# A change to a kernel

A Trainium2 kernel in Tile. Each change is traced through the code before it is run; then its result is given, and at the end why.

## The inputs

The reference program's inputs, by name, type and shape:

~~~text
L0_attn_x: float32 [16, 256, 128]
L0_attn_ln_g: float32 [128]
L0_attn_ln_b: float32 [128]
L0_attn_w_qkv: float32 [1024, 128]
L0_attn_w_out: float32 [128, 512]
L0_ffn_router_w: float32 [128, 8]
L0_ffn_router_b: float32 [8]
L0_ffn_sw1: float32 [128, 256]
L0_ffn_sb1: float32 [256]
L0_ffn_sw2: float32 [256, 128]
L0_ffn_sb2: float32 [128]
L0_ffn_rw1: float32 [8, 128, 256]
L0_ffn_rb1: float32 [8, 256]
L0_ffn_rw2: float32 [8, 256, 128]
L0_ffn_rb2: float32 [8, 128]
L1_attn_ln_w: float32 [128]
L1_attn_ln_b: float32 [128]
L1_attn_uv_w: float32 [640, 128]
L1_attn_uv_b: float32 [640]
L1_attn_gamma: float32 [2, 128]
L1_attn_beta: float32 [2, 128]
L1_attn_w: float32 [127]
L1_attn_o_w: float32 [128, 256]
L1_attn_o_b: float32 [128]
L1_ffn_gate_w: float32 [32, 128]
L1_ffn_gate_bias: float32 [32]
L1_ffn_expert_gate: float32 [32, 64, 128]
L1_ffn_expert_up: float32 [32, 64, 128]
L1_ffn_expert_down: float32 [32, 128, 64]
L1_ffn_shared_gate: float32 [128, 128]
L1_ffn_shared_up: float32 [128, 128]
L1_ffn_shared_down: float32 [128, 128]
~~~

## The kernel

This version passes the check below.

~~~python
import math
from contextlib import ExitStack
import numpy as np
import concourse.bass as bass
import concourse.tile as tile
from concourse import mybir
from concourse.masks import make_identity
from concourse._compat import with_exitstack
F32 = mybir.dt.float32
I32 = mybir.dt.int32
U32 = mybir.dt.uint32
AF = mybir.ActivationFunctionType
ALU = mybir.AluOpType
AX = mybir.AxisListType
PSUM = bass.MemoryType.PSUM
P = 128
B, N, D = 16, 256, 128
T = B * N
G = 512
NG = T // G
NC = G // P
HEADS, DH = 8, 64
E0, H0 = 8, 256
E1, I1 = 32, 64
NGRP = 4
GE = E1 // NGRP
RT = 256
NT0 = 2 * T // RT + E0 - 1
W0 = 2 * H0 + 2
EPS = 1e-5
NEG = -3.4028234663852886e38
TAKEN = -(2.0 ** 127)
ROUTED = 2.5
VEC = {}
for _n, _k in (("ln_g", 1), ("ln_b", 1), ("sb1", 2), ("sb2", 1), ("ln_w1", 1), ("ln_b1", 1),
               ("ub", 2), ("bb", 1), ("bsb", 1), ("g", 2), ("gs", 2), ("be", 2), ("bes", 2), ("ob", 1)):
    VEC[_n] = (sum(k for _, k in VEC.values()), _k)
NVEC = sum(k for _, k in VEC.values())
@with_exitstack
def two_layers(ctx: ExitStack, tc: tile.TileContext, a: dict, out: bass.AP):
    nc = tc.nc
    x_d = a["x"]
    const = ctx.enter_context(tc.tile_pool(name="const", bufs=1))
    keep = ctx.enter_context(tc.tile_pool(name="keep", bufs=NG))
    small = ctx.enter_context(tc.tile_pool(name="small", bufs=4))
    ps = ctx.enter_context(tc.tile_pool(name="ps", bufs=1, space=PSUM))
    rows = ctx.enter_context(tc.tile_pool(name="rows", bufs=2, space=bass.MemoryType.DRAM))
    banks = {"s": 2, "t": 2, "o": 1, "mm": 3}
    turn = [["mm"], 0]
    def bank(tag, name):
        return ps.tile([P, G], F32, tag=tag, name=name, bufs=banks[tag])
    def mm_tile(name):
        tags, n = turn
        turn[1] += 1
        return bank(tags[n % len(tags)], name)
    def acc_tile(name):
        return bank("t", name)
    def load(name, shape, src=None, eng=None, pool=const):
        t = pool.tile(shape, F32, tag=name, name=name)
        (eng or nc.scalar).dma_start(out=t, in_=a[name] if src is None else src)
        return t
    xs = []
    for g in range(NG):
        xg = const.tile([P, NC, D], F32, tag=f"x{g}", name=f"x{g}")
        xs.append(xg)
    x_r = x_d.rearrange("(g c p) d -> g p c d", p=P, c=NC)
    nc.sync.dma_start(out=xs[0], in_=x_r[0])
    vec = load("vec", [P, NVEC])
    first = ExitStack()
    w_a = first.enter_context(tc.tile_pool(name="w_a", bufs=1))
    wv = load("wv", [P, 512], pool=w_a)
    wqk = load("wqk", [P, 512], pool=w_a)
    wqks = load("wqks", [P, 512], pool=w_a)
    cosq = load("cosq", [P, N], pool=w_a, eng=nc.sync)
    sinq = load("sinq", [P, N], pool=w_a, eng=nc.sync)
    cosk = load("cosk", [P, N], pool=w_a, eng=nc.sync)
    sink = load("sink", [P, N], pool=w_a, eng=nc.sync)
    mask = load("mask", [P, 2, N], pool=w_a, eng=nc.sync)
    wo = load("wo", [P, 4, D], pool=w_a)
    rtw = load("rtw", [P, E0])
    rtb = load("rtb", [P, NC, E0], src=a["rtb"].partition_broadcast(P))
    tie0 = load("tie0", [P, E0 * E0], src=a["tie0"].partition_broadcast(P))
    for g in range(1, NG):
        nc.sync.dma_start(out=xs[g], in_=x_r[g])
    upper = load("upper", [P, P])
    steps = load("steps", [P, T // RT], src=a["steps"].partition_broadcast(P))
    tiles = load("tiles", [P, NT0], src=a["tiles"].partition_broadcast(P))
    sw1 = load("sw1", [P, H0])
    sw2 = load("sw2", [P, 2, D])
    rb2 = load("rb2", [E0, D])
    gtw = load("gtw", [P, E1])
    gtb = load("gtb", [P, NC, E1], src=a["gtb"].partition_broadcast(P))
    tieg = load("tieg", [P, NGRP * NGRP], src=a["tieg"].partition_broadcast(P))
    def col(name, i=0):
        at = VEC[name][0] + i
        return vec[:, at : at + 1]
    ident = const.tile([P, P], F32, tag="ident", name="ident")
    make_identity(nc, ident)
    mhalf = const.tile([P, NC], F32, tag="mhalf", name="mhalf")
    nc.gpsimd.memset(mhalf, -0.5)
    ones = const.tile([P, P], F32, tag="ones", name="ones")
    nc.gpsimd.memset(ones, 1.0)
    xn_all = w_a.tile([P, NG * NC, D], F32, tag="xn_all", name="xn_all")
    r2_all = const.tile([P, NG, NC], F32, tag="r2_all", name="r2_all")
    rk_all = const.tile([P, NG * NC, E0], F32, tag="rk_all", name="rk_all")
    pr_all = const.tile([P, NG * NC, E0], F32, tag="pr_all", name="pr_all")
    w0_all = const.tile([P, NG * NC, E0], F32, tag="w0_all", name="w0_all")
    slot_w = const.tile([P, 2, NG * NC], F32, tag="slot_w", name="slot_w")
    slot_at = const.tile([P, 2, NG * NC], U32, tag="slot_at", name="slot_at")
    tile_off = const.tile([P, NT0], I32, tag="tile_off", name="tile_off")
    x_rows = rows.tile([NT0 * RT, D], F32, tag="x_rows", name="x_rows", bufs=1)
    y_rows = rows.tile([NT0 * RT, D], F32, tag="y_rows", name="y_rows", bufs=1)
    def normalise(dst, src, name):
        st = small.tile([P, NC, 6], F32, tag="bst", name=f"bst_{name}")
        mv = small.tile([P, NC, 2], F32, tag="bmv", name=f"bmv_{name}")
        for c in range(NC):
            nc.vector.bn_stats(out=st[:, c, :], in_=src[:, c, :])
        for c in range(NC):
            nc.vector.bn_aggr(out=mv[:, c, :], in_=st[:, c, :])
        ve = small.tile([P, NC], F32, tag="bve", name=f"bve_{name}")
        nc.vector.tensor_scalar(ve, mv[:, :, 1], EPS, None, ALU.add)
        rs = small.tile([P, NC], F32, tag="brs", name=f"brs_{name}")
        nc.gpsimd.tensor_tensor(rs, ve, mhalf, ALU.pow)
        for c in range(NC):
            nc.vector.tensor_scalar(
                dst[:, c, :], src[:, c, :], mv[:, c, 0:1], rs[:, c : c + 1], ALU.subtract, ALU.mult
            )
        return mv[:, :, 1], rs
    def again(r2, var, rs, name):
        ve = small.tile([P, NC], F32, tag="bve2", name=f"bve2_{name}")
        nc.vector.tensor_tensor(ve, rs, rs, ALU.mult)
        nc.vector.tensor_tensor(ve, ve, var, ALU.mult)
        nc.vector.tensor_scalar(ve, ve, EPS, None, ALU.add)
        nc.gpsimd.tensor_tensor(r2, ve, mhalf, ALU.pow)
    def scaled(dst, src, r2):
        for c in range(NC):
            nc.vector.tensor_scalar(dst[:, c, :], src[:, c, :], r2[:, c : c + 1], None, ALU.mult)
    def transposed(src, name):
        t = mm_tile(name)
        for c in range(NC):
            nc.tensor.transpose(t[:, c * P : (c + 1) * P], src[:, c, :], ident)
        return t
    def weights_transposed(w, n, pool, name):
        t = mm_tile(f"{name}_ps")
        for c in range(NC):
            nc.tensor.transpose(t[:n, c * P : (c + 1) * P], w[:, c, :], ident)
        s = pool.tile([n, G], F32, tag=name, name=name)
        nc.vector.tensor_copy(s, t[:n, :])
        return s
    def stored(wT, n, name):
        d = rows.tile([n, G], F32, tag=f"rows{n}", name=f"rows_{name}")
        nc.sync.dma_start(out=d, in_=wT)
        return d
    def before(rank, v, tie, n, name):
        v_o = v.unsqueeze(2).to_broadcast([P, NC, n, n])
        v_i = v.unsqueeze(3).to_broadcast([P, NC, n, n])
        gt = small.tile([P, NC, n, n], F32, tag=f"gt{n}", name=f"gt_{name}", bufs=2)
        eq = small.tile([P, NC, n, n], F32, tag=f"eq{n}", name=f"eq_{name}", bufs=2)
        nc.vector.tensor_tensor(gt, v_o, v_i, ALU.is_gt)
        nc.vector.tensor_tensor(eq, v_o, v_i, ALU.is_equal)
        nc.vector.tensor_tensor(
            eq.rearrange("p c i j -> p c (i j)"),
            eq.rearrange("p c i j -> p c (i j)"),
            tie.unsqueeze(1).to_broadcast([P, NC, n * n]),
            ALU.mult,
        )
        nc.vector.tensor_tensor(gt, gt, eq, ALU.add)
        nc.vector.tensor_reduce(rank, gt, AX.X, ALU.add)
    def route0(g, xnT):
        ps_r = mm_tile(f"rt_{g}")
        ps_r = ps_r[:, : NC * E0].rearrange("p (c e) -> p c e", e=E0)
        for c in range(NC):
            nc.tensor.matmul(ps_r[:, c, :], xnT[:, c * P : (c + 1) * P], rtw, start=True, stop=True)
        yield
        lg = small.tile([P, NC, E0], F32, tag="lg", name=f"lg_{g}")
        nc.vector.tensor_tensor(lg, ps_r, rtb, ALU.add)
        mx = small.tile([P, NC], F32, tag="rmx", name=f"rmx_{g}")
        nc.vector.tensor_reduce(mx, lg, AX.X, ALU.max)
        nc.vector.tensor_tensor(lg, lg, mx.unsqueeze(2).to_broadcast([P, NC, E0]), ALU.subtract)
        pr = pr_all[:, g * NC : (g + 1) * NC, :]
        nc.scalar.activation(pr, lg, AF.Exp)
        yield
        sm = small.tile([P, NC], F32, tag="rsm", name=f"rsm_{g}")
        nc.vector.tensor_reduce(sm, pr, AX.X, ALU.add)
        nc.vector.reciprocal(sm, sm)
        nc.vector.tensor_tensor(pr, pr, sm.unsqueeze(2).to_broadcast([P, NC, E0]), ALU.mult)
        before(rk_all[:, g * NC : (g + 1) * NC, :], pr, tie0, E0, f"r0_{g}")
        yield
    scattered = []
    def places0(wk):
        nch = NG * NC
        fl = lambda t: t.rearrange("p n e -> p (n e)")
        top, sel = (wk.tile([P, nch, E0], F32, tag=f"m{i}", name=f"m{i}", bufs=1) for i in range(2))
        nc.vector.tensor_scalar(fl(sel), fl(rk_all), 2.0, None, ALU.is_lt)
        nc.vector.tensor_scalar(fl(top), fl(rk_all), 0.0, None, ALU.is_equal)
        nc.vector.tensor_tensor(fl(w0_all), fl(sel), fl(pr_all), ALU.mult)
        yield
        acc = sel
        for i in range(5):
            k = 1 << i
            nxt = wk.tile([P, nch, E0], F32, tag=f"cum{i % 2}", name=f"cum{i}", bufs=1)
            nc.vector.tensor_copy(nxt[:, :k, :], acc[:, :k, :])
            nc.vector.tensor_tensor(nxt[:, k:, :], acc[:, k:, :], acc[:, : nch - k, :], ALU.add)
            acc = nxt
            if i == 2:
                yield
        ex = wk.tile([P, nch, E0], F32, tag="ex", name="ex", bufs=1)
        nc.vector.tensor_tensor(ex, acc, sel, ALU.subtract)
        pos_ps = mm_tile("pos_ps")[:, : nch * E0]
        nc.tensor.matmul(pos_ps, upper, fl(sel), start=True, stop=False)
        nc.tensor.matmul(pos_ps, ones, fl(ex), start=False, stop=True)
        cnt = mm_tile("cnt_ps")[:, :E0]
        nc.tensor.matmul(cnt, ones, acc[:, nch - 1, :], start=True, stop=True)
        yield
        ns = T // RT
        full = wk.tile([P, E0, ns], F32, tag="full", name="full", bufs=1)
        nc.vector.tensor_tensor(
            full, cnt.unsqueeze(2).to_broadcast([P, E0, ns]), steps.unsqueeze(1).to_broadcast([P, E0, ns]), ALU.is_gt
        )
        used = wk.tile([P, E0], F32, tag="used", name="used", bufs=1)
        nc.vector.tensor_reduce(used, full, AX.X, ALU.add)
        low = wk.tile([P, E0, E0], F32, tag="low", name="low", bufs=1)
        nc.vector.tensor_tensor(
            low, used.unsqueeze(1).to_broadcast([P, E0, E0]), tie0.rearrange("p (i j) -> p i j", j=E0), ALU.mult
        )
        begin = wk.tile([P, E0], F32, tag="begin", name="begin", bufs=1)
        nc.vector.tensor_reduce(begin, low, AX.X, ALU.add)
        row0 = wk.tile([P, E0], F32, tag="row0", name="row0", bufs=1)
        nc.vector.tensor_scalar(row0, begin, float(RT), None, ALU.mult)
        pos = wk.tile([P, nch, E0], F32, tag="pos", name="pos", bufs=1)
        nc.vector.tensor_tensor(
            pos, pos_ps.rearrange("p (n e) -> p n e", e=E0), row0.unsqueeze(1).to_broadcast([P, nch, E0]), ALU.add
        )
        yield
        nc.vector.tensor_tensor(fl(sel), fl(sel), fl(top), ALU.subtract)
        for s, m in enumerate((top, sel)):
            at = wk.tile([P, nch, E0], F32, tag="at", name=f"at{s}", bufs=1)
            nc.vector.tensor_tensor(at, m, pos, ALU.mult)
            atr = wk.tile([P, nch], F32, tag="atr", name=f"atr{s}", bufs=1)
            nc.vector.tensor_reduce(atr, at, AX.X, ALU.add)
            nc.vector.tensor_copy(slot_at[:, s, :], atr)
        yield
        for s, m in enumerate((top, sel)):
            nc.vector.tensor_tensor(m, m, pr_all, ALU.mult)
            nc.vector.tensor_reduce(slot_w[:, s, :], m, AX.X, ALU.add)
        yield
        le = wk.tile([P, NT0, E0], F32, tag="le", name="le", bufs=1)
        nc.vector.tensor_tensor(
            le, begin.unsqueeze(1).to_broadcast([P, NT0, E0]), tiles.unsqueeze(2).to_broadcast([P, NT0, E0]), ALU.is_le
        )
        ex_t = wk.tile([P, NT0], F32, tag="ex_t", name="ex_t", bufs=1)
        nc.vector.tensor_reduce(ex_t, le, AX.X, ALU.add)
        nc.vector.tensor_scalar(ex_t, ex_t, -1.0, None, ALU.add)
        off = wk.tile([P, NT0], F32, tag="off", name="off", bufs=1)
        nc.vector.tensor_scalar(off, ex_t, float(P), None, ALU.mult)
        nc.vector.tensor_copy(tile_off, off)
        yield
    def scatter0(n):
        for s in range(2):
            ins = nc.gpsimd.indirect_dma_start(
                out=x_rows, out_offset=bass.IndirectOffsetOnAxis(ap=slot_at[:, s, n : n + 1], axis=0),
                in_=xn_all[:, n, :], in_offset=None, bounds_check=NT0 * RT - 1, oob_is_err=True,
            )
            if scattered:
                tc.declare_no_dep(ins.ins, group="places", reason="no two of them write the same row")
            tc.add_to_no_dep_group("places", ins.ins)
            scattered.append(ins)
    yTs, xnTs = [], []
    with first as pa:
        wk = pa.enter_context(tc.tile_pool(name="wkA", bufs=2))
        def routed(g):
            xn = xn_all[:, g * NC : (g + 1) * NC, :]
            again(r2_all[:, g, :], *normalise(xn, xs[g], f"a{g}"), f"b{g}")
            yield
            t = transposed(xn, f"xnT_{g}")
            xnT = keep.tile([P, G], F32, tag="xnT", name=f"xnTs_{g}")
            nc.scalar.copy(xnT, t)
            xnTs.append(xnT)
            yield
            yield from route0(g, xnT)
        xhTs0, vs, oTs, heads = {}, {}, {}, {}
        def prepare(g):
            xh = wk.tile([P, NC, D], F32, tag="xh", name=f"xh_{g}")
            scaled(xh, xn_all[:, g * NC : (g + 1) * NC, :], r2_all[:, g, :])
            yield
            t = transposed(xh, f"xhT_{g}")
            xhT = wk.tile([P, G], F32, tag="xhT", name=f"xhTs_{g}")
            nc.scalar.activation(xhT, t, AF.Identity, bias=col("ln_b"), scale=col("ln_g"))
            xhTs0[g] = xhT
            vs[g] = wk.tile([P, NC, 512], F32, tag="v", name=f"v_{g}")
            yield
        def values(g, c):
            pv = mm_tile(f"pv_{g}_{c}")
            nc.tensor.matmul(pv, xhTs0[g][:, c * P : (c + 1) * P], wv, start=True, stop=True)
            later.append(lambda: nc.scalar.copy(vs[g][:, c, :], pv))
        def over(t):
            return t.unsqueeze(1).to_broadcast([P, 2, N])
        later, turning = [], []
        def rotated(n):
            g, hp = divmod(n, 4)
            h = slice(hp * P, (hp + 1) * P)
            pq = mm_tile(f"pq_{g}_{hp}")
            nc.tensor.matmul(pq, wqk[:, h], xhTs0[g], start=True, stop=True)
            pw = mm_tile(f"pw_{g}_{hp}")
            nc.tensor.matmul(pw, wqks[:, h], xhTs0[g], start=True, stop=True)
            heads[n] = got = []
            def half(what, cs, sn, eng):
                r = wk.tile([P, 2, N], F32, tag=f"rot{what}", name=f"{what}_{g}_{hp}", bufs=3)
                s = wk.tile([P, 2, N], F32, tag="rots", name=f"s{what}_{g}_{hp}", bufs=3)
                nc.vector.tensor_tensor(r, pq.rearrange("p (b n) -> p b n", n=N), over(cs), ALU.mult)
                nc.vector.tensor_tensor(s, pw.rearrange("p (b n) -> p b n", n=N), over(sn), ALU.mult)
                eng.tensor_tensor(r, r, s, ALU.add)
                got.append(r)
            turning.extend((
                lambda: half("q", cosq, sinq, nc.gpsimd), lambda: half("k", cosk, sink, nc.vector)
            ))
        def scores(s):
            q, k = heads[s // 2]
            b = s % 2
            pr = wk.tile([P, 2, 2, N], F32, tag="pr", name=f"p_{s}", bufs=3)
            mx = small.tile([P, 4], F32, tag="amx", name=f"mx_{s}")
            nm = small.tile([P, 4], F32, tag="anm", name=f"nm_{s}")
            sp = [bank("s", f"s_{s}_{h}").rearrange("p (i j) -> p i j", j=N) for h in range(2)]
            for i in range(2):
                for h in range(2):
                    rows = slice(h * DH, (h + 1) * DH)
                    nc.tensor.matmul(
                        sp[h][:, i, :], q[rows, b, i * P : (i + 1) * P], k[rows, b, :], start=True, stop=True
                    )
            for h in range(2):
                for i in range(2):
                    nc.vector.tensor_tensor_reduce(
                        out=pr[:, h, i, :], in0=sp[h][:, i, :], in1=mask[:, i, :], scale=1.0, scalar=NEG,
                        op0=ALU.add, op1=ALU.max, accum_out=mx[:, 2 * h + i : 2 * h + i + 1],
                    )
                nc.vector.tensor_scalar(nm[:, 2 * h : 2 * h + 2], mx[:, 2 * h : 2 * h + 2], -1.0, None, ALU.mult)
            return pr, nm
        def exponentials(s, pr, nm):
            sm = small.tile([P, 4], F32, tag="asm", name=f"sm_{s}")
            for n in range(4):
                row = pr[:, n // 2, n % 2, :]
                nc.scalar.activation(
                    row, row, AF.Exp, bias=nm[:, n : n + 1], scale=1.0, accum_out=sm[:, n : n + 1]
                )
            return sm
        def divided(s, pr, sm):
            nc.vector.reciprocal(sm, sm)
            for n in range(4):
                row = pr[:, n // 2, n % 2, :]
                nc.vector.tensor_scalar(row, row, sm[:, n : n + 1], None, ALU.mult)
        def turned0(s, pr):
            tps = []
            for h in range(2):
                tp = bank("t", f"t_{s}_{h}")
                for j in range(2):
                    for i in range(2):
                        at = j * N + i * P
                        nc.tensor.transpose(tp[:, at : at + P], pr[:, h, i, j * P : (j + 1) * P], ident)
                tps.append(tp)
            return tps
        def evicted(s, tps):
            pT = wk.tile([P, 2, 2, N], F32, tag="pT", name=f"pT_{s}")
            for h in range(2):
                nc.scalar.copy(pT[:, h].rearrange("p j i -> p (j i)"), tps[h])
            return pT
        def attended(s, pT):
            g, (hp, b) = s // 8, divmod(s % 8, 2)
            if s % 8 == 0:
                oTs[g] = wk.tile([P, 4, G], F32, tag="oT", name=f"oT_{g}")
            op = bank("o", f"o_{s}")[:, :N]
            for j in range(2):
                for h in range(2):
                    nc.tensor.matmul(
                        op[h * DH : (h + 1) * DH, :],
                        vs[g][:, 2 * b + j, (2 * hp + h) * DH : (2 * hp + h + 1) * DH],
                        pT[:, h, j, :], start=(j == 0), stop=(j == 1),
                    )
            nc.scalar.copy(oTs[g][:, hp, b * N : (b + 1) * N], op)
        def project(g):
            oT = oTs.pop(g)
            yp = mm_tile(f"y0_{g}")
            for hp in range(4):
                nc.tensor.matmul(yp, wo[:, hp, :], oT[:, hp, :], start=(hp == 0), stop=(hp == 3))
            yT = keep.tile([P, G], F32, tag="yT", name=f"yT_{g}")
            nc.scalar.activation(yT, yp, AF.Identity, bias=col("sb2"))
            yTs.append(yT)
        NS = NG * 8
        sc, pTs, sms = {}, {}, {}
        order = mybir.EngineType
        with tc.manual_schedule(engines={order.PE, order.DVE, order.Activation, order.Pool}):
            routing = {g: routed(g) for g in range(NG)}
            preparing = {g: prepare(g) for g in range(NG)}
            def step(gens, g, n=1):
                if 0 <= g < NG:
                    for _ in range(n):
                        next(gens[g], None)
            step(routing, 0)
            step(preparing, 0, 2)
            rotated(0)
            for f in turning:
                f()
            turning.clear()
            step(routing, 0, 2)
            step(routing, 1)
            step(preparing, 1)
            for c in range(NC):
                values(0, c)
            for f in later:
                f()
            later.clear()
            step(routing, 0, 2)
            step(routing, 1)
            rotated(1)
            for s in range(-2, NS + 1):
                g, r = divmod(s, 8)
                if 0 <= s < NS:
                    tps = turned0(s, sc.pop(s)[0])
                if 0 <= s + 1 < NS:
                    sms[s + 1] = exponentials(s + 1, *sc[s + 1])
                if 0 <= s < NS:
                    pTs[s] = evicted(s, tps)
                for f in later:
                    f()
                later.clear()
                for f in turning:
                    f()
                turning.clear()
                if s < 0:
                    step(routing, 1, 2)
                else:
                    if s % 4 == 0:
                        step(routing, s // 4 + 1)
                    step(routing, s // 4 + 2)
                if s == 24:
                    placing = places0(wk)
                if 24 <= s < 31:
                    next(placing)
                if r == 0:
                    step(preparing, g + 1)
                if s >= 0 and r == 6:
                    step(preparing, g + 2)
                if 0 <= s + 1 < NS:
                    divided(s + 1, sc[s + 1][0], sms.pop(s + 1))
                if s + 2 < NS:
                    sc[s + 2] = scores(s + 2)
                if s >= 1:
                    attended(s - 1, pTs.pop(s - 1))
                if s % 2 and 2 <= (s + 5) // 2 < NS // 2:
                    rotated((s + 5) // 2)
                if s < 0:
                    continue
                if r == 2 and g:
                    project(g - 1)
                if r in (4, 6) and g + 1 < NG:
                    values(g + 1, r - 4)
                    values(g + 1, r - 3)
                if s == 10:
                    zero = w_a.tile([P, 2 * D], F32, tag="zero", name="zero")
                    nc.gpsimd.memset(zero, 0.0)
                    x_r0 = x_rows.rearrange("(t p c) d -> p t (c d)", p=P, c=2)
                    nc.sync.dma_start(out=x_r0, in_=zero.unsqueeze(1).to_broadcast([P, NT0, 2 * D]))
                if 30 <= s < 62:
                    scatter0(s - 30)
            project(NG - 1)
    turn[0] = ["mm", "s", "mm", "o", "mm", "s"]
    late = ctx.enter_context(tc.tile_pool(name="late", bufs=1))
    spread = ctx.enter_context(tc.tile_pool(name="spread", bufs=4))
    uvu = load("uvu", [P, 256], pool=late, eng=nc.sync)
    uvv = load("uvv", [P, 256], pool=late, eng=nc.sync)
    uvb = load("uvb", [P, P], pool=late, eng=nc.sync)
    uvs = load("uvs", [P, P], pool=late, eng=nc.sync)
    vb = load("vb", [P, 256], src=a["vb"].partition_broadcast(P), pool=late, eng=nc.sync)
    cosr = load("cosr", [P, N], pool=late, eng=nc.sync)
    sinr = load("sinr", [P, N], pool=late, eng=nc.sync)
    biasT = load("biasT", [P, 2, N], pool=late, eng=nc.sync)
    ow = load("ow", [P, 2, D], pool=late, eng=nc.sync)
    sg = load("sg", [P, P], pool=late, eng=nc.sync)
    su = load("su", [P, P], pool=late, eng=nc.sync)
    sd = load("sd", [P, D], pool=late, eng=nc.sync)
    with ExitStack() as pb:
        wk = pb.enter_context(tc.tile_pool(name="wkB", bufs=2))
        def shared0(g):
            wT = weights_transposed(w0_all[:, g * NC : (g + 1) * NC], E0, wk, "wT0")
            yp = acc_tile(f"y1_{g}")
            nc.tensor.matmul(yp, rb2, wT, start=True, stop=False)
            for c in range(2):
                hp = mm_tile(f"hs_{g}_{c}")
                nc.tensor.matmul(hp, sw1[:, c * P : (c + 1) * P], xnTs[g], start=True, stop=True)
                h = wk.tile([P, G], F32, tag="hs", name=f"hss_{g}_{c}", bufs=4)
                nc.scalar.activation(h, hp, AF.Gelu, bias=col("sb1", c))
                nc.tensor.matmul(yp, sw2[:, c, :], h, start=False, stop=(c == 1))
            nc.vector.tensor_tensor(yTs[g], yTs[g], yp, ALU.add)
        xr = x_rows.rearrange("(t c p) d -> t p c d", p=P, c=2)
        yr = y_rows.rearrange("(t c p) d -> t p c d", p=P, c=2)
        offs = {}
        def fetched(t):
            if t % 8 == 0:
                n = min(8, NT0 - t)
                got = nc.values_load_multi_w_load_instructions(
                    tile_off[0:1, t : t + n], engines=[mybir.EngineType.SP], min_val=0, max_val=(E0 - 1) * P,
                    skip_runtime_bounds_check_because="a count of comparisons, from 0 to 7, times 128",
                )[1]
                for i in range(n):
                    offs[t + i] = got[i]
            we = wk.tile([P, W0], F32, tag="we", name=f"we_{t}", bufs=6)
            nc.sync.dma_start(out=we, in_=a["ex0"][bass.ds(offs[t], P), :])
            xt = wk.tile([P, 2, D], F32, tag="xt", name=f"xt_{t}", bufs=6)
            ins = nc.sync.dma_start(out=xt, in_=xr[t])
            for sc in scattered:
                tc.add_manual_dep(
                    ins.ins, sc.ins.name, mybir.DependencyInfo(mybir.DependencyClass.Sync, mybir.DependencyReason.DATA),
                    reason="rows from all tokens",
                )
            return we, xt
        def turned(t, we, xt):
            tp = mm_tile(f"xtT_{t}")[:, :RT]
            for c in range(2):
                nc.tensor.transpose(tp[:, c * P : (c + 1) * P], xt[:, c, :], ident)
            xT = wk.tile([P, RT], F32, tag="xT", name=f"xT_{t}", bufs=4)
            nc.vector.tensor_copy(xT, tp)
            return we, xT
        def hidden(t, we, xT):
            hp = mm_tile(f"h0_{t}").rearrange("p (c t) -> p c t", t=RT)
            h = wk.tile([P, 2, RT], F32, tag="h", name=f"h0s_{t}", bufs=4)
            for c in range(2):
                nc.tensor.matmul(hp[:, c, :], we[:, c * P : (c + 1) * P], xT, start=True, stop=True)
            for c in range(2):
                at = 2 * H0 + c
                nc.scalar.activation(h[:, c, :], hp[:, c, :], AF.Gelu, bias=we[:, at : at + 1])
            return we, h
        def down(t, we, h):
            yp = mm_tile(f"yr_{t}")[:, : 2 * D].rearrange("p (c d) -> p c d", d=D)
            for ch in range(2):
                for c in range(2):
                    nc.tensor.matmul(
                        yp[:, ch, :], h[:, c, ch * P : (ch + 1) * P], we[:, H0 + c * D : H0 + (c + 1) * D],
                        start=(c == 0), stop=(c == 1),
                    )
            y = wk.tile([P, 2, D], F32, tag="yt", name=f"yt_{t}", bufs=4)
            nc.vector.tensor_copy(y, yp)
            nc.sync.dma_start(out=yr[t], in_=y)
        shared0(0)
        stage = [fetched, turned, hidden, down]
        at = [0, 4, 5, 6]
        state = {}
        for t in range(NT0 + at[-1]):
            for f, d in zip(stage, at):
                i = t - d
                if 0 <= i < NT0:
                    state[i] = f(i, *state.get(i, ()))
        for g in range(1, NG):
            shared0(g)
        eg = load("eg", [P, E1 // 2, P], pool=late, eng=nc.sync)
        eu = load("eu", [P, E1 // 2, P], pool=late, eng=nc.sync)
        ed = load("ed", [P, E1 // 2, D], pool=late, eng=nc.sync)
    with ExitStack() as pc:
        wk = pc.enter_context(tc.tile_pool(name="wkC", bufs=2))
        xn1Ts, xhTs, scs = {}, {}, {}
        def finish0(g):
            yg = wk.tile([P, NC * 2, D], F32, tag="yg", name=f"yg_{g}", bufs=1)
            for c in range(NC):
                for s in range(2):
                    nc.gpsimd.indirect_dma_start(
                        out=yg[:, 2 * c + s, :], out_offset=None, in_=y_rows,
                        in_offset=bass.IndirectOffsetOnAxis(
                            ap=slot_at[:, s, g * NC + c : g * NC + c + 1], axis=0
                        ),
                        bounds_check=NT0 * RT - 1, oob_is_err=True,
                    )
            yield
            t = transposed(yTs[g].rearrange("p (c t) -> p c t", t=P), f"yt_{g}")
            nc.vector.tensor_tensor(xs[g], xs[g], t.rearrange("p (c d) -> p c d", d=D), ALU.add)
            for c in range(NC):
                for s in range(2):
                    nc.vector.scalar_tensor_tensor(
                        xs[g][:, c, :], yg[:, 2 * c + s, :], slot_w[:, s, g * NC + c : g * NC + c + 1],
                        xs[g][:, c, :], ALU.mult, ALU.add,
                    )
            yield
            xn = wk.tile([P, NC, D], F32, tag="xn", name=f"xn1_{g}")
            r2 = small.tile([P, NC], F32, tag="brs2", name=f"brs2_{g}")
            again(r2, *normalise(xn, xs[g], f"c{g}"), f"d{g}")
            nc.gpsimd.tensor_tensor(xs[g], xs[g], xn, ALU.add)
            t = transposed(xn, f"xn1T_{g}")
            xnT = wk.tile([P, G], F32, tag="xn1T", name=f"xn1Ts_{g}")
            nc.scalar.copy(xnT, t)
            xn1Ts[g] = xnT
            yield
            xh = wk.tile([P, NC, D], F32, tag="xh", name=f"xh1_{g}")
            scaled(xh, xn, r2)
            t = transposed(xh, f"xh1T_{g}")
            xhT = wk.tile([P, G], F32, tag="xh1T", name=f"xh1Ts_{g}")
            nc.scalar.activation(xhT, t, AF.Identity, bias=col("ln_b1"), scale=col("ln_w1"))
            xhTs[g] = xhT
            yield
            gl = mm_tile(f"gl_{g}")
            for c in range(NC):
                nc.tensor.matmul(
                    gl[:, c * E1 : (c + 1) * E1], xnT[:, c * P : (c + 1) * P], gtw, start=True, stop=True
                )
            sc = wk.tile([P, NC, E1], F32, tag="sc", name=f"sc_{g}")
            nc.scalar.activation(sc.rearrange("p c e -> p (c e)"), gl[:, : NC * E1], AF.Sigmoid)
            scs[g] = sc
            yield
        def route1(g):
            sc = scs[g]
            ch = small.tile([P, NC, E1], F32, tag="ch", name=f"ch_{g}")
            nc.vector.tensor_tensor(ch, sc, gtb, ALU.add)
            t8 = small.tile([P, NC * NGRP, 8], F32, tag="t8", name=f"t8_{g}")
            chg = ch.rearrange("p c (q e) -> p (c q) e", e=GE)
            for n in range(NC * NGRP):
                nc.vector.max(out=t8[:, n, :], in_=chg[:, n, :])
            gs = small.tile([P, NC, NGRP], F32, tag="gsum", name=f"gs_{g}")
            nc.vector.tensor_tensor(gs.rearrange("p c q -> p (c q)"), t8[:, :, 0], t8[:, :, 1], ALU.add)
            rk = small.tile([P, NC, NGRP], F32, tag="grk", name=f"grk_{g}")
            before(rk, gs, tieg, NGRP, f"r1_{g}")
            nc.vector.tensor_scalar(rk, rk, 2.0, None, ALU.is_lt)
            nc.vector.tensor_tensor(
                chg, chg, rk.rearrange("p c q -> p (c q)").unsqueeze(2).to_broadcast([P, NC * NGRP, GE]), ALU.mult
            )
            nc.vector.tensor_scalar(ch, ch, 0.0, None, ALU.add)
            m8 = small.tile([P, NC, 8], F32, tag="m8", name=f"m8_{g}")
            rp = small.tile([P, NC, E1], F32, tag="rp", name=f"rp_{g}")
            for c in range(NC):
                nc.vector.max(out=m8[:, c, :], in_=ch[:, c, :])
            for c in range(NC):
                nc.vector.match_replace(
                    out=rp[:, c, :], in_to_replace=m8[:, c, :], in_values=ch[:, c, :], imm_value=TAKEN
                )
            w = small.tile([P, NC, E1], F32, tag="w1", name=f"w1_{g}")
            nc.vector.scalar_tensor_tensor(w, rp, TAKEN, sc, ALU.is_equal, ALU.mult)
            sm = small.tile([P, NC], F32, tag="wsm", name=f"wsm_{g}")
            nc.vector.tensor_reduce(sm, w, AX.X, ALU.add)
            nc.vector.tensor_scalar(sm, sm, 1e-20, None, ALU.add)
            nc.vector.reciprocal(sm, sm)
            nc.vector.tensor_tensor(w, w, sm.unsqueeze(2).to_broadcast([P, NC, E1]), ALU.mult)
            nc.vector.tensor_scalar(w, w, ROUTED, None, ALU.mult)
            d = stored(weights_transposed(w, E1, wk, "wT1"), E1, f"r1_{g}")
            got = []
            pairs = d.rearrange("(n two) t -> two n t", two=2)
            for q in range(E1 // 4):
                bc = spread.tile([P, 2, G], F32, tag="bc", name=f"bc1_{g}_{q}")
                for h in range(2):
                    nc.sync.dma_start(
                        out=bc[h * I1 : (h + 1) * I1],
                        in_=pairs[h, 2 * q : 2 * q + 2, :].partition_broadcast(I1),
                    )
                got.append(bc)
            return got
        def gau(g, zp):
            xhT = xhTs[g]
            u = wk.tile([P, 2, G], F32, tag="u", name=f"u_{g}", bufs=1)
            base = []
            for what, w, b in (("b", uvb, col("bb")), ("s", uvs, col("bsb"))):
                pb_ = mm_tile(f"pb{what}_{g}")
                nc.tensor.matmul(pb_, w, xhT, start=True, stop=True)
                t = wk.tile([P, G], F32, tag=f"base{what}", name=f"base{what}_{g}", bufs=1)
                nc.scalar.activation(t, pb_, AF.Silu, bias=b)
                base.append(t)
            v = wk.tile([P, NC, 256], F32, tag="v1", name=f"v1_{g}")
            for c2 in range(NC // 2):
                pv = mm_tile(f"pv1_{g}_{c2}").rearrange("p (c e) -> p c e", e=256)
                for c in range(2):
                    at = (2 * c2 + c) * P
                    nc.tensor.matmul(pv[:, c, :], xhT[:, at : at + P], uvv, start=True, stop=True)
                vv = v[:, 2 * c2 : 2 * c2 + 2, :]
                nc.vector.tensor_tensor(vv, pv, vb.unsqueeze(1).to_broadcast([P, 2, 256]), ALU.add)
                nc.scalar.activation(vv, vv, AF.Silu)
            for e in range(2):
                pu = mm_tile(f"pu_{g}_{e}")
                nc.tensor.matmul(pu, uvu[:, e * P : (e + 1) * P], xhT, start=True, stop=True)
                nc.scalar.activation(u[:, e, :], pu, AF.Silu, bias=col("ub", e))
            qk = []
            for n in range(2):
                r = wk.tile([P, 2, N], F32, tag=f"r1{n}", name=f"r1{n}_{g}")
                s = wk.tile([P, 2, N], F32, tag="r1s", name=f"r1s{n}_{g}")
                rf, sf = (t.rearrange("p b n -> p (b n)") for t in (r, s))
                nc.vector.tensor_scalar(rf, base[0], col("g", n), col("be", n), ALU.mult, ALU.add)
                nc.vector.tensor_scalar(sf, base[1], col("gs", n), col("bes", n), ALU.mult, ALU.add)
                nc.vector.tensor_tensor(r, r, cosr.unsqueeze(1).to_broadcast([P, 2, N]), ALU.mult)
                nc.gpsimd.tensor_tensor(s, s, sinr.unsqueeze(1).to_broadcast([P, 2, N]), ALU.mult)
                nc.gpsimd.tensor_tensor(r, r, s, ALU.add)
                qk.append(r)
            q, k = qk
            gated = wk.tile([P, 2, G], F32, tag="gated", name=f"gated_{g}")
            yield
            kerns = []
            for b in range(2):
                sp = mm_tile(f"s1_{g}_{b}")
                for j in range(2):
                    nc.tensor.matmul(
                        sp[:, j * N : (j + 1) * N], k[:, b, j * P : (j + 1) * P], q[:, b, :], start=True, stop=True
                    )
                kn = wk.tile([P, 2, N], F32, tag="kn", name=f"kn_{g}_{b}")
                kf = kn.rearrange("p j i -> p (j i)")
                nc.vector.scalar_tensor_tensor(
                    kf, sp, 1.0 / math.sqrt(128.0), biasT.rearrange("p j i -> p (j i)"), ALU.mult, ALU.add
                )
                nc.vector.scalar_tensor_tensor(kf, kf, 0.0, kf, ALU.max, ALU.mult)
                kerns.append(kn)
            yield
            for b in range(2):
                op = mm_tile(f"o1_{g}_{b}").rearrange("p (e i) -> p e i", i=N)
                for e in range(2):
                    for j in range(2):
                        nc.tensor.matmul(
                            op[:, e, :], v[:, 2 * b + j, e * P : (e + 1) * P], kerns[b][:, j, :],
                            start=(j == 0), stop=(j == 1),
                        )
                at = slice(b * N, (b + 1) * N)
                nc.vector.tensor_tensor(gated[:, :, at], op, u[:, :, at], ALU.mult)
            yield
            for e in range(2):
                nc.tensor.matmul(zp, ow[:, e, :], gated[:, e, :], start=False, stop=False)
            yield
        def finish1(g, zp):
            z = wk.tile([P, G], F32, tag="z", name=f"z_{g}", bufs=1)
            nc.scalar.activation(z, zp, AF.Identity, bias=col("ob"))
            t = transposed(z.rearrange("p (c t) -> p c t", t=P), f"zt_{g}")
            o = wk.tile([P, NC, D], F32, tag="o", name=f"out_{g}")
            nc.vector.tensor_tensor(o, xs[g], t.rearrange("p (c d) -> p c d", d=D), ALU.add)
            nc.sync.dma_start(out=out.rearrange("(g c p) d -> g p c d", p=P, c=NC)[g], in_=o)
        last = None
        for _ in finish0(0):
            pass
        wT = None
        for g in range(NG):
            xnT = xn1Ts[g]
            zp = acc_tile(f"z_{g}")
            queue = []
            attention = gau(g, zp)
            if g == 0:
                wT = route1(0)
                next(attention)
                next(attention)
            wT_next = None
            coming = finish0(g + 1) if g + 1 < NG else None
            for n in range(-1, E1 // 2):
                wg, wu, wd = (sg, su, sd) if n < 0 else (eg[:, n, :], eu[:, n, :], ed[:, n, :])
                gp = mm_tile(f"g1_{g}_{n}")
                nc.tensor.matmul(gp, wg, xnT, start=True, stop=True)
                up = mm_tile(f"u1_{g}_{n}")
                nc.tensor.matmul(up, wu, xnT, start=True, stop=True)
                h = wk.tile([P, G], F32, tag="h1", name=f"h1_{g}_{n}", bufs=4)
                nc.scalar.activation(h, gp, AF.Silu)
                nc.vector.tensor_tensor(h, h, up, ALU.mult)
                if n >= 0:
                    nc.vector.tensor_tensor(h, h, wT[n // 2][:, n % 2, :], ALU.mult)
                queue.append((wd, h))
                if len(queue) > 2:
                    w, r = queue.pop(0)
                    nc.tensor.matmul(zp, w, r, start=(n == 1), stop=False)
                if n == 0 and last is not None:
                    finish1(*last)
                if n in (2, 5, 8, 11) and not (g == 0 and n < 8):
                    next(attention)
                if n in (-1, 3, 4, 6, 7) and coming is not None:
                    next(coming)
                if n == 9 and g + 1 < NG:
                    wT_next = route1(g + 1)
            for w, r in queue:
                nc.tensor.matmul(zp, w, r, start=False, stop=(r is queue[-1][1]))
            wT = wT_next
            last = (g, zp)
        finish1(*last)
def _tables():
    f = np.float32
    c = {}
    inv = (f(1.0) / (10000.0 ** (np.arange(0, DH, 2) / DH)).astype(f)).astype(f)
    t = np.arange(3 * P, dtype=f)
    ang = (t[:, None] * inv[None, :]).astype(f).astype(np.float64)
    sbase = (np.arange(0, DH, 2) + 0.4 * DH) / (1.4 * DH)
    scale = sbase[None, :] ** ((t[:, None] - 192.0) / 64.0)
    def rows(m):
        return np.ascontiguousarray(np.tile(m.T, (4, 1)).astype(f))
    sign = np.repeat([-1.0, 1.0, -1.0, 1.0], 32)[:, None].astype(f)
    q, k = slice(P, 3 * P), slice(0, 2 * P)
    c["cosq"] = rows(np.cos(ang[q]) * scale[q] * DH ** -0.5)
    c["sinq"] = rows(np.sin(ang[q]) * scale[q] * DH ** -0.5) * sign
    c["cosk"] = rows(np.cos(ang[k]) / scale[k])
    c["sink"] = rows(np.sin(ang[k]) / scale[k]) * sign
    i, j = np.arange(N)[:, None], np.arange(N)[None, :]
    m = np.where(np.abs(i - j) > P, f(NEG), f(0)).astype(f)
    c["mask"] = m.reshape(2, P, N).transpose(1, 0, 2)
    inv = (10000.0 ** (np.arange(64) / 64)).astype(f)
    ang = (np.arange(N, dtype=f)[:, None] * inv[None, :]).astype(f).astype(np.float64)
    c["cosr"] = np.tile(np.cos(ang).T, (2, 1)).astype(f)
    c["sinr"] = np.concatenate([-np.sin(ang).T, np.sin(ang).T]).astype(f)
    c["upper"] = np.triu(np.ones((P, P), f), 1)
    c["steps"], c["tiles"] = np.arange(T // RT, dtype=f) * RT, np.arange(NT0, dtype=f)
    for name, n in (("tie0", E0), ("tieg", NGRP)):
        c[name] = np.tril(np.ones((n, n), f), -1).reshape(-1)
    return {n: np.ascontiguousarray(v, dtype=f) for n, v in c.items()}
def _laid_out(v):
    d = {}
    d["x"] = v["L0_attn_x"].reshape(T, D)
    qk, vv = v["L0_attn_w_qkv"][:512], v["L0_attn_w_qkv"][512:]
    d["wqk"] = qk.T
    d["wqks"] = qk.reshape(HEADS, 2, 32, D)[:, ::-1].reshape(512, D).T
    d["wv"] = vv.T
    d["wo"] = v["L0_attn_w_out"].T.reshape(4, P, D).transpose(1, 0, 2)
    d["rtw"] = v["L0_ffn_router_w"]
    d["rtb"] = np.tile(v["L0_ffn_router_b"], (NC, 1))
    d["sw1"] = v["L0_ffn_sw1"]
    d["sw2"] = v["L0_ffn_sw2"].reshape(2, P, D).transpose(1, 0, 2)
    d["ex0"] = np.concatenate([
        v["L0_ffn_rw1"], v["L0_ffn_rw2"].reshape(E0, 2, P, D).transpose(0, 2, 1, 3).reshape(E0, P, H0),
        v["L0_ffn_rb1"].reshape(E0, 2, P).transpose(0, 2, 1)], axis=2).reshape(E0 * P, W0)
    d["rb2"] = v["L0_ffn_rb2"]
    uw, ub = v["L1_attn_uv_w"], v["L1_attn_uv_b"]
    def swap(m):
        return np.concatenate([m[64:], m[:64]])
    d["uvu"], d["uvv"] = uw[:256].T, uw[256:512].T
    d["uvb"], d["uvs"] = uw[512:].T, swap(uw[512:]).T
    d["vb"] = ub[256:512]
    w = v["L1_attn_w"]
    diagonals = np.concatenate([np.repeat(w[:1], 65), w, w, np.repeat(w[126:], 192)])
    toeplitz = np.lib.stride_tricks.sliding_window_view(diagonals[::-1], N)[::-1]
    d["biasT"] = toeplitz.reshape(2, P, N).transpose(1, 0, 2)
    d["ow"] = v["L1_attn_o_w"].T.reshape(2, P, D).transpose(1, 0, 2)
    d["gtw"] = v["L1_ffn_gate_w"].T
    d["gtb"] = np.tile(v["L1_ffn_gate_bias"], (NC, 1))
    for n, src in (("eg", "expert_gate"), ("eu", "expert_up")):
        d[n] = v["L1_ffn_" + src].reshape(E1 // 2, P, D).transpose(2, 0, 1)
    d["ed"] = v["L1_ffn_expert_down"].reshape(E1 // 2, 2, D, I1).transpose(1, 3, 0, 2).reshape(P, E1 // 2, D)
    d["sg"], d["su"] = v["L1_ffn_shared_gate"].T, v["L1_ffn_shared_up"].T
    d["sd"] = v["L1_ffn_shared_down"].T
    ga, be = v["L1_attn_gamma"], v["L1_attn_beta"]
    cols = {
        "ln_g": v["L0_attn_ln_g"], "ln_b": v["L0_attn_ln_b"], "sb1": v["L0_ffn_sb1"].reshape(2, P),
        "sb2": v["L0_ffn_sb2"], "ln_w1": v["L1_attn_ln_w"],
        "ln_b1": v["L1_attn_ln_b"], "ub": ub[:256].reshape(2, P), "bb": ub[512:], "bsb": swap(ub[512:]),
        "g": ga, "gs": np.stack([swap(r) for r in ga]), "be": be, "bes": np.stack([swap(r) for r in be]),
        "ob": v["L1_attn_o_b"],
    }
    d["vec"] = np.concatenate([cols[n].reshape(-1, P) for n in VEC]).T
    return {n: np.ascontiguousarray(m) for n, m in d.items()}
def kernel(**inputs):
    import concourse.bacc as _bacc
    from concourse.bass_utils import run_bass_kernel_spmd as _run
    arrays = {**_laid_out({n: np.asarray(m) for n, m in inputs.items()}), **_tables()}
    nc = _bacc.Bacc("TRN2", target_bir_lowering=False, num_devices=1)
    given, args = {}, {}
    for name, m in arrays.items():
        given[f"in_{name}_dram"] = m
        args[name] = nc.dram_tensor(f"in_{name}_dram", m.shape, mybir.dt.from_np(m.dtype), kind="ExternalInput").ap()
    got = nc.dram_tensor("out_0_dram", (T, D), F32, kind="ExternalOutput").ap()
    with tile.TileContext(nc) as tc:
        two_layers(tc, args, got)
    r = _run(nc, [given], core_ids=[0])
    return r.results[0]["out_0_dram"].reshape(B, N, D)
~~~

## The check

Each version is built for the chip and then run in the instruction-level simulator with its race detector on. The run must end, and the outputs must be finite and agree with the reference within bounds. A version can fail by a data race, a semaphore race, a deadlock, NaN or inf, wrong values, a read of memory that it has not written, or a refusal by the build. The simulator fills memory that was never written with NaN and refuses most reads of bytes that still belong to an earlier tile. Tile gives a tile its slot at its first write; tiles of one tag take their slots in the order in which the code first writes them, while other ready work may be reordered; a deadlock over slots is found when the kernel is built.

## Change 1, to the kernel above

~~~diff
--- before.py
+++ after.py
@@ -317,7 +317,7 @@
         def scores(s):
             q, k = heads[s // 2]
             b = s % 2
-            pr = wk.tile([P, 2, 2, N], F32, tag="pr", name=f"p_{s}", bufs=3)
+            pr = wk.tile([P, 2, 2, N], F32, tag="pr", name=f"p_{s}", bufs=4)
             mx = small.tile([P, 4], F32, tag="amx", name=f"mx_{s}")
             nm = small.tile([P, 4], F32, tag="anm", name=f"nm_{s}")
             sp = [bank("s", f"s_{s}_{h}").rearrange("p (i j) -> p i j", j=N) for h in range(2)]
@@ -411,38 +411,37 @@
             step(routing, 0, 2)
             step(routing, 1)
             rotated(1)
-            for s in range(-2, NS + 1):
+            pieces = [(routing, g) for g in range(2, NG) for _ in range(6)]
+            for s in range(-3, NS + 1):
                 g, r = divmod(s, 8)
                 if 0 <= s < NS:
                     tps = turned0(s, sc.pop(s)[0])
-                if 0 <= s + 1 < NS:
-                    sms[s + 1] = exponentials(s + 1, *sc[s + 1])
+                if 0 <= s + 2 < NS:
+                    sms[s + 2] = exponentials(s + 2, *sc[s + 2])
                 if 0 <= s < NS:
                     pTs[s] = evicted(s, tps)
                 for f in later:
                     f()
                 later.clear()
+                if 0 <= s + 1 < NS:
+                    divided(s + 1, sc[s + 1][0], sms.pop(s + 1))
+                if s + 3 < NS:
+                    sc[s + 3] = scores(s + 3)
                 for f in turning:
                     f()
                 turning.clear()
                 if s < 0:
                     step(routing, 1, 2)
-                else:
-                    if s % 4 == 0:
-                        step(routing, s // 4 + 1)
-                    step(routing, s // 4 + 2)
-                if s == 24:
-                    placing = places0(wk)
-                if 24 <= s < 31:
-                    next(placing)
+                elif s < len(pieces):
+                    step(*pieces[s])
                 if r == 0:
                     step(preparing, g + 1)
                 if s >= 0 and r == 6:
                     step(preparing, g + 2)
-                if 0 <= s + 1 < NS:
-                    divided(s + 1, sc[s + 1][0], sms.pop(s + 1))
-                if s + 2 < NS:
-                    sc[s + 2] = scores(s + 2)
+                if s == len(pieces):
+                    placing = places0(wk)
+                if len(pieces) <= s < len(pieces) + 7:
+                    next(placing)
                 if s >= 1:
                     attended(s - 1, pTs.pop(s - 1))
                 if s % 2 and 2 <= (s + 5) // 2 < NS // 2:
@@ -459,8 +458,9 @@
                     nc.gpsimd.memset(zero, 0.0)
                     x_r0 = x_rows.rearrange("(t p c) d -> p t (c d)", p=P, c=2)
                     nc.sync.dma_start(out=x_r0, in_=zero.unsqueeze(1).to_broadcast([P, NT0, 2 * D]))
-                if 30 <= s < 62:
-                    scatter0(s - 30)
+                if 43 <= s < 63:
+                    for n in range((s - 43) * 8 // 5, (s - 42) * 8 // 5):
+                        scatter0(n)
             project(NG - 1)
     turn[0] = ["mm", "s", "mm", "o", "mm", "s"]
     late = ctx.enter_context(tc.tile_pool(name="late", bufs=1))
@@ -539,7 +539,8 @@
             y = wk.tile([P, 2, D], F32, tag="yt", name=f"yt_{t}", bufs=4)
             nc.vector.tensor_copy(y, yp)
             nc.sync.dma_start(out=yr[t], in_=y)
-        shared0(0)
+        for g in range(NG):
+            shared0(g)
         stage = [fetched, turned, hidden, down]
         at = [0, 4, 5, 6]
         state = {}
@@ -548,8 +549,6 @@
                 i = t - d
                 if 0 <= i < NT0:
                     state[i] = f(i, *state.get(i, ()))
-        for g in range(1, NG):
-            shared0(g)
         eg = load("eg", [P, E1 // 2, P], pool=late, eng=nc.sync)
         eu = load("eu", [P, E1 // 2, P], pool=late, eng=nc.sync)
         ed = load("ed", [P, E1 // 2, D], pool=late, eng=nc.sync)
~~~

### Trace

1. The diff, hunk by hunk.
 - `scores`: tag "pr" goes from 3 to 4 buffers. Each is 2·2·256·4 = 4096 B per partition, so SBUF grows by 4 KiB while `wkA` is open.
 - Loop: it starts at s = -3. `exponentials` runs for s+2, `divided` for s+1, `scores` for s+3. `divided` and `scores` now come before the `turning` flush and before the generators. Tags "pr", "amx", "anm", "asm", "rots", "rotq", "rotk" and banks "s" are touched.
 - Routing is stepped from `pieces`, one entry per s. `places0` starts at s == len(pieces). PSUM tag "mm" is touched.
 - Scatters: `43 <= s < 63`, indices `(s - 43) * 8 // 5` up to `(s - 42) * 8 // 5`.
 - `shared0` runs for all g before the expert loop instead of around it. Tags "t", "mm", "s", "o", "wT0", "hs" and `yTs` are touched.

2. Are the "pr" slots enough? Trip s writes p_{s+3}, exponentiates p_{s+2}, divides p_{s+1} and transposes p_s. With four slots p_{s+3} takes the slot of p_{s-1}, whose last reader is `turned0(s-1)`, one trip earlier on PE. At s=-3 p_0 is written; at s=1 p_4 replaces p_0, read by `turned0(0)` at s=0. Four slots fit exactly.

3. The small tiles have four buffers each. nm_s is written at trip s-3 and read at s-2; sm_s is written at s-2 and read at s-1 by `divided`, which pops it. For s=-2, `exponentials(0)` finds `sc[0]`, stored at s=-3. For the last trips, `scores` stops at s=60 (p_63), `exponentials` at 61, `divided` at 62, `turned0` at 63 and `attended(63)` at 64. All keys exist.

4. Is a head pair ready when `scores` now runs before `turning`? `rotated(n)` is called at s = 2n-5 and its closures run at s = 2n-4. `scores(2n)` runs at s = 2n-3. For n=2: called at -1, closed at 0, used at 1. For n=1: called before the loop, closed at -3, used at -1. For n=0: closed before the loop. For n=31: called at 57, closed at 58, used at 59. The two `r` tiles have three buffers. Pair n+3 is written at 2n+2, and the last scores of pair n (unit 2n+1) come at 2n-2. No pair is missing.

5. Does routing run ahead of its users? `pieces` has 6 groups × 6 = 36 entries. Group 2 steps at s=0..5, group 7 at s=30..35. `routed` has five yields, so each finishes. `prepare(2)` first steps at s=6, after group 2's normalise at s=0; `prepare(7)` first steps at s=46, after s=30. Groups 0 and 1 receive 5 and 8 steps. All `rk_all` is written by s=34, before `places0` at 36.

6. Do scatters find their indices? `places0` has seven yields and is stepped at s=36..42; `slot_at` is written in the fifth step, s=40. Scatter trips start at 43: s=43 covers n=0, s=44 covers n=1..2, s=62 covers n=30..31. All 32 indices are covered once. The zero fill at s=10 comes earlier in code and shares `x_rows`, and the scatters are freed only from each other.

7. PSUM tag "mm" has three slots: `banks = {"s": 2, "t": 2, "o": 1, "mm": 3}`, and `turn = [["mm"], 0]` through this phase. Which mm tiles live across a trip boundary?
 - `rotated` holds pq and pw from odd s to the `turning` flush in the next even trip.
 - `values` holds two pv tiles from r=4 or 6 to the `later` flush in the next trip.
 - `route0` holds rt from its third step to its fourth.
 - `places0` holds `pos_ps` and `cnt` from its third step to its fourth.

8. Routing first. The third step falls at s = 2, 8, 14, 20, 26, 32. At s=14 and s=20, rt is followed by two pv tiles: three live, which fits. At s=26 `project(2)` is followed by its own ACT reader and frees its bank. The pv tiles go at the next `later` flush and rt at the next step. Three slots hold.

9. Now `places0`. Trip s=36 ends at the first yield; s=37 ends at the yield in `if i == 2`; s=38 runs to `cnt`, writing `pos_ps` and `cnt`. Their readers, `full` and `pos`, are in the step taken at s=39. At s=38, divmod(38, 8) = (4, 6), so `if r in (4, 6) and g + 1 < NG` calls `values(5, 2)` and `values(5, 3)`. Each writes one mm tile, whose only reader is the closure in `later`, run at s=39. Tiles from before are gone: rotated(21) of s=37 is consumed by `turning` at s=38 before the placing step, and pv of s=36 by `later` at s=37. Live at the write of pv_5_3: `pos_ps`, `cnt`, pv_5_2, then the fourth. Three slots exist.

10. Can one of the three be released before that matmul? The whole loop is inside `tc.manual_schedule` over PE, DVE, Activation and Pool, so each of those queues is taken here as following code order.
 - pv_5_2 is freed by an ACT copy at s=39, placed after `evicted(39)` on ACT. That needs `turned0(39)` on PE, which is behind the matmul of pv_5_3.
 - `cnt` and `pos_ps` are freed by DVE at s=39, placed after the `tensor_tensor_reduce` lines of `scores(42)`. Those need PE matmuls of s=39, again behind pv_5_3.
 
 Every release waits for PE to pass the instruction that waits for the release. Whichever slot pv_5_3 would be given, the cycle closes.

11. Did the earlier placement avoid this? There the third step was at s=26, r=2, where the only following mm tile was `project(2)`, freed by its own activation. `rotated` at s=27 came after the fourth step. The move to s=38 therefore introduces the fourth tile.

12. Remaining hunk: `shared0` reads `w0_all`, `xnTs[g]` and `yTs[g]`, all written in the first phase, `yTs[7]` by the last `project`. "yT" has eight buffers. Each yp on "t" is read by its own DVE add, so two banks suffice. `finish0` still follows. This closes.

13. Weighing: data order, indices and slots for "pr" and the heads hold. The mm tag needs four live banks at s=38 with three available, on every schedule that respects the manual order. Tile's slot allocation should find this cycle while building, before any value is computed. The forecast is a deadlock over PSUM slots; the remaining doubt is how strictly the manual schedule, whose body is not printed, holds the order.

Verdict before the run: it deadlocks (chance of passing: 6 in 100).

### Result

The version deadlocked.

~~~text
DeadlockException: Deadlock detected!
Tile pv_5_3_2864 (needed by I-2865, InstMatmult from kernel.py::294) is waiting for a slot of tag 'mm' of pool 'ps' (bufs=3); all of that tag's slots are held by cnt_ps_2854, pos_ps_2851, pv_5_2_2862.
If the tiles on a line above must be live at the same time, raise bufs= for their tag or give some of them another tag.
  line 847, in kernel: with tile.TileContext(nc) as tc:
~~~

## Trying a fix

Steps 9 and 10 found this fault: pos_ps_2851, cnt_ps_2854 and pv_5_2_2862 hold all three 'mm' slots while pv_5_3_2864 waits. A repair must keep the third placing step off trips that call values or rotated; starting at 38 puts it at 40, with indices ready before 43.

~~~diff
--- before.py
+++ after.py
@@ -439,7 +439,7 @@
                 if s >= 0 and r == 6:
                     step(preparing, g + 2)
-                if s == len(pieces):
+                if s == len(pieces) + 2:
                     placing = places0(wk)
-                if len(pieces) <= s < len(pieces) + 7:
+                if len(pieces) + 2 <= s < len(pieces) + 9:
                     next(placing)
                 if s >= 1:
~~~

At s=40 only the transpose of prepare(6) takes an mm bank, before the placing step and with its own ACT reader. The fourth step at 41 precedes rotated(23), so no fourth tile is held. slot_at is complete at 42, one trip before the first scatter. The seventh step falls at 44. A fault past the deadlock could still show. Chance of passing: 88 in 100.

The patched version passed the check.

The run confirms that this deadlock is gone and that none surfaced behind it; the patched version was not run on a chip. The patch cures the fault for the check and gives up two trips of the lead between `slot_at` and the first scatter. "A repair must keep" is too strong: reading `cnt` and `pos_ps` before the yield that follows `cnt` would also mend it. No run tested another hunk alone.

## Why change 1 failed

The rule is that, when live tiles hold all the slots of a tag, a fixed order may not place the release of every one of them behind the instruction that waits for a slot. It comes from the slot count in `banks` and the code order inside `tc.manual_schedule`. Before the change, the third placing step fell in a trip with no `values` or `rotated` call, and the one "mm" tile taken after it had its own reader right behind it.

On a chip. The build stops while the instructions are being ordered, so no program exists and nothing reaches a chip.

The trace in hindsight. Steps 9 and 10 decided it: the count of live tiles and the check that no release can come first. Both hold.

Step 10 rested on an assumed reading of `manual_schedule`, whose body is not printed; both results agree with that reading. The trace named no second fault, and the patched version showed none.

To carry over. When a generator's step is moved to another trip of a manually ordered loop, follow the tiles of its PSUM tag in code order from first write to last reader, those held from one trip into the next included, and compare the most that are live at once with the tag's buffers.
